# A change to a kernel

A Trainium2 kernel in raw Bass. Each change is traced through the code before it is run; then its result is given, and at the end why.

## The kernel

This version passes the check below. Parts that the changes do not touch are left out, as marked.

~~~python
import math
from contextlib import ExitStack
from itertools import islice
import concourse.bass as bass
from concourse import mybir
def rgcn_residual_layernorm(nc, x, src, dst, etype, w_all, b1, b2, out):
    f32, f32r, bf16, i32 = mybir.dt.float32, mybir.dt.float32r, mybir.dt.bfloat16, mybir.dt.int32
    ALU, ACT, AX = mybir.AluOpType, mybir.ActivationFunctionType, mybir.AxisListType
    N, D = x.shape
    E = src.shape[0]
    Q = w_all.shape[0]
    R = Q // 2 - 1
    P = 128
# ... lines 14 to 37 stand in the diff
    RAW_USES = [len(range(s, RT, NRAW)) for s in range(NRAW)]
    IDX_CUT = (RT + 1) // 2
    STEPS = 2 * T
    BANKS = 4
    CJ = 10
    CHUNKS = EJ // CJ
    ROOT1 = R // 2
    MEAN1 = R
    ROOT2 = R + 1
    MEAN2 = Q - 1
    NEAR = 5
    EPS = 1e-5
    assert T % 2 == 0 and STEPS % BANKS == 0 and EJ % CJ == 0 and CHUNKS < STEPS and R == 8 and T == 10
    ctx = ExitStack()
    with ctx:
        def sb(name, shape, dt=f32):
            return ctx.enter_context(nc.sbuf_tensor(name, shape, dt))
        def sem(name):
            return ctx.enter_context(nc.semaphore(name))
        y = nc.dram_tensor("y", (R * N, D), f32).ap()
        table = nc.dram_tensor("edge_table", (P * COLS, 2), i32).ap()
        h_high = sb("h_high", [P, K, T * P], f32r)
        h_low = sb("h_low", [P, K, T * P], f32r)
        w_high = sb("w_high", [P, 2, K, HALF], f32r)
        w_low = sb("w_low", [P, 2, K, HALF], f32r)
        w_raw = sb("w_raw", [P, K, HALF])
        y_stage = sb("y_stage", [P, BANKS, HALF])
        one_hot = sb("one_hot", [P, 2, BT, P], f32r)
        bias = sb("bias", [P, 2, D])
        edges = sb("edges", [P, COLS, 2], i32)
        dst_local = sb("dst_local", [P, R, BT * T])
        bucket_gid = sb("bucket_gid", [P, R, BT * T], i32)
        bucket_base = sb("bucket_base", [P, R, BT * T])
        inv_count = sb("inv_count", [P, NB])
        index_a = sb("index_a", [P, IDX_CUT], i32)
        index_b = sb("index_b", [P, RT - IDX_CUT], i32)
# ... lines 74 to 76 left out
        before = sb("before", [P, P], bf16)
# ... lines 78 to 85 left out
        payload = sb("payload", [EP, EJ, 2], i32)
        position = sb("position", [EP, EJ], i32)
        dl_bf = sb("dl_bf", [EP, EJ], bf16)
        key_bf = sb("key_bf", [EP, EJ], bf16)
        small = sb("small", [P, 4, NB])
        small_bf = sb("small_bf", [P, 3, NB], bf16)
        edge_i = sb("edge_i", [EP, 4, EJ], i32)
        top = nc.sbuf_base if isinstance(nc.sbuf_base, int) else nc.sbuf_base()
        region = sb("region", [P, (T + NRAW + 2 * NSPLIT + 2) * D])
        base = -(-top // 32) * 32
        def at(name, shape, dt, offset):
            return nc.alloc_sbuf_tensor_at(name, shape, dt, offset=base + offset * 4)
        A0, G0, X0 = 0, T * D, (T + NRAW + 2 * NSPLIT) * D
        acc = at("acc", [P, T, D], f32, A0)
        raw = at("raw", [P, NRAW, D], f32, G0)
        g_high = at("g_high", [P, NSPLIT, D], f32r, G0 + NRAW * D)
        g_low = at("g_low", [P, NSPLIT, D], f32r, G0 + (NRAW + NSPLIT) * D)
        x_rows = at("x_rows", [P, 2, D], f32, X0)
        is_key = at("is_key", [EP, NB, EJ], bf16, G0)
        assert NB * EJ * 2 <= (NRAW + 2 * NSPLIT) * D * 4
# ... lines 106 to 113 stand in the diff
        agg = ctx.enter_context(nc.psum_tensor("agg", [P, 2, 2, 512], f32))
        def turned(n, hh, t):
# ... lines 116 to 121 stand in the diff
        x_loaded = [sem(f"x_loaded{s}") for s in range(2)]
        bias_loaded = sem("bias_loaded")
        table_cleared = sem("table_cleared")
        dve_step = sem("dve_step")
        pool_step = sem("pool_step")
# ... lines 127 to 132 left out
        table_loaded = sem("table_loaded")
# ... lines 134 to 146 left out
        raw_loaded = [sem(f"raw_loaded{s}") for s in range(NRAW)]
        high_ready = sem("high_ready")
        low_ready = sem("low_ready")
# ... lines 150 to 152 left out
        residual_loaded = [sem(f"residual_loaded{s}") for s in range(2)]
# ... lines 154 to 158 left out
        out_stored = sem("out_stored")
# ... lines 160 to 180 left out
        def averaging(g, r, n):
            def actions(s):
                todo = [("sum", g, r, t) for t in range(T) if s == 2 + (4 * t + 3) // 5]
                if s >= T:
                    todo.append(("average", g + 1, 0, s - T))
                if s > T:
                    todo.append(("turn", n, None, s - T - 1))
                return todo
            return actions
        def completing(s):
# ... lines 191 to 205 left out
        def _(sp):
            def load_unit(q, h):
                u = unit(q, h)
                if not (isinstance(q, int) and u == 0):
                    sp.wait_ge(w_high_ready, u)
                    sp.wait_ge(w_low_ready, u)
                w = w_all[bass.ds(q, 1), :, h * HALF:(h + 1) * HALF].rearrange("o (k p) n -> p (o k) n", p=P)
                sp.dma_start(w_raw[:], w).then_inc(w_loaded, 16)
# ... lines 214 to 220 stand in the diff
                    store_y(yc, r, s)
                    if s == 8:
                        load_unit(q + 1, 0)
                    if s == 14:
                        load_unit(q + 1, 1)
            def load_x(t):
# ... lines 227 to 234 stand in the diff
                sp.dma_start(edge_i[:, n, :], a.rearrange("(p j) -> p j", p=EP)).then_inc(keys_loaded, 16)
            load_x(2)
            load_x(3)
            load_unit(0, 1)
            for n, b in enumerate((b1, b2)):
                sp.dma_start(bias[:, n, :], b.rearrange("(o n) -> o n", o=1).to_broadcast([P, D]))\
                    .then_inc(bias_loaded, 16)
            sp.wait_ge(consts_set, 1)
            sp.dma_start(table.rearrange("(p c) w -> p (c w)", p=P),
                         edges[:].rearrange("p c w -> p (c w)")).then_inc(table_cleared, 16)
            for s in range(STEPS):
# ... lines 246 to 252 left out
                if s == STEPS - 1:
                    sp.dma_start(y[0:N, :], x).then_inc(x_copied, 16)
            with sp.Fori(1, ROOT1) as q:
                relation(q, q, q + 1)
            load_unit(ROOT1 + 1, 0)
# ... lines 258 to 263 stand in the diff
            load_unit(ROOT2, 0)
# ... lines 265 to 271 stand in the diff
            for t in range(T):
# ... lines 273 to 279 stand in the diff
                        load_unit(ROOT2 + 2, 0)
                    if s == 14:
                        load_unit(ROOT2 + 2, 1)
            with sp.Fori(2, R) as r:
# ... lines 284 to 290 stand in the diff
            steps = [0]
            def link(ins):
                steps[0] += 1
                ins.then_inc(pool_step, 1)
                pool.wait_ge(pool_step, steps[0])
            pool.memset(edges[:, :, 0], R * N)
            link(pool.memset(edges[:, :, 1], -1))
            pool.memset(before[:], 1.0)
            pool.memset(ones[:], 1.0)
            pool.memset(eps[:], EPS)
            pool.iota(column_i[:], [[1, P]], base=0, channel_multiplier=0)
            pool.iota(bucket_gid[:].rearrange("p r (t b) -> p r t b", b=BT),
                      [[T * P, R], [P, T], [0, BT]], base=0, channel_multiplier=0)
            link(pool.memset(identity[:], 0.0))
            pool.affine_select(out=identity[:], in_=identity[:], compare_op=ALU.not_equal, fill=1.0, base=0,
                               pattern=[[-1, P]], channel_multiplier=1)
            link(pool.affine_select(out=before[:], in_=before[:], compare_op=ALU.is_gt, fill=0.0, base=0,
                                    pattern=[[1, P]], channel_multiplier=-1))
            pool.nop().then_inc(consts_set, 1)
            row_limit = pool.to_reg(R * N - 1)
            def low_of_unit(q, h):
                u = unit(q, h)
                pool.wait_ge(w_high_ready, u + 1)
                pool.tensor_tensor(w_low[:, h], w_raw[:], w_high[:, h].bitcast(f32), ALU.subtract)\
# ... lines 315 to 321 stand in the diff
                n = buf.shape[1]
                pool.tensor_copy(buf[:], edges[:, bass.ds(r * RT + first, n), 0]).then_inc(index_loaded, 1)
                wait_both(index_loaded, count)
            def wait_y(layer, r):
                for s in range(BANKS):
                    pool.wait_ge(y_stored[s], 16 * (STEPS // BANKS) * (stored_before(layer, r) + 1))
            def gather(g, r, i, written, following):
                slot = i % NRAW
                prev = i - NRAW if i >= NRAW else max(range(slot, RT, NRAW)) - RT
                wait_both(low_ready, NRAW + RT * g + prev + 1)
                if i == NRAW + 1:
                    load_index(1, r, 2 * g + 2)
                if i == IDX_CUT + NRAW + 1 and following is not None:
                    load_index(0, following, 2 * g + 3)
                col = index_a[:, i:i + 1] if i < IDX_CUT else index_b[:, i - IDX_CUT:i - IDX_CUT + 1]
                pool.indirect_dma_start(raw[:, slot, :], None, y[0:written * N, :],
# ... lines 338 to 345 stand in the diff
                with pool.If(n > 0):
                    pool.wait_ge(low_ready, NRAW + RT * g)
                    wait_y(layer, R - 1)
                    with pool.Fori(0, n) as i:
                        pool.wait_ge(spill_added[layer], NB * i + 1)
                        pool.tensor_copy(spill_index[:], edges[:, bass.ds(i + MAIN, 1), 0])\
                            .then_inc(spill_copied[layer], 1)
                        wait_both(spill_copied[layer], i + 1)
                        pool.indirect_dma_start(raw[:, 0, :], None, y,
                                                bass.IndirectOffsetOnAxis(ap=spill_index[:], axis=0),
# ... lines 356 to 359 left out
            for u in range(1, NEAR):
                low_of_unit(u // 2, u % 2)
            pool.wait_ge(table_cleared, 16)
            pool.wait_ge(positions_ready, 1)
            for j in range(EJ):
                pool.indirect_dma_start(table, bass.IndirectOffsetOnAxis(ap=position[:, j:j + 1], axis=0),
                                        payload[:, j, :], None).then_inc(scattered, 16)
# ... lines 367 to 386 stand in the diff
                pool.tensor_tensor(x_rows[:, t % 2, :], x_rows[:, t % 2, :], bias[:, 1, :], ALU.add)\
                    .then_inc(x_biased, 1)
            with pool.Fori(1, R - 2) as r:
# ... lines 390 to 398 stand in the diff
        @block.scalar
        def _(act):
            def high_of_unit(q, h):
                u = unit(q, h)
# ... lines 403 to 406 left out
            def high_of_tile(g, i):
                slot = i % NRAW
                act.wait_ge(raw_loaded[slot], 16 * (RAW_USES[slot] * g + i // NRAW + 1))
                prev = i - NSPLIT if i >= NSPLIT else max(range(SLOT[i], RT, NSPLIT)) - RT
                act.wait_ge(tile_used, NSPLIT + RT * g + prev + 1)
                act.activation(g_high[:, SLOT[i], :], raw[:, slot, :], ACT.Copy).then_inc(high_ready, 1)
            def bucket(g, t):
                for i in range(FIRST[t], END[t]):
# ... lines 415 to 422 left out
            def relu(t):
                act.wait_ge(bucket_added, 2 + T * (R - 1) + t + 1)
                act.wait_ge(root_kept, STEPS + T + t + 1)
                act.activation(acc[:, t, :], acc[:, t, :], ACT.Relu).then_inc(relu_done, 1)
            def stage_y(yc, k, s, bank):
# ... lines 428 to 430 left out
                act.activation(y_stage[:, s % BANKS, :], prod[:, bank, 0:HALF], ACT.Copy)\
                    .then_inc(y_staged, 1)
            def matrix(q, yc, bank, actions=lambda s: [], more=True, spilled=None, ahead=False, high_at=1):
                cut = SPILL_STEP[spilled[0]] if spilled else -1
                order = [(s, a) for s in range(STEPS) for a in actions(s) if a[0] != "turn"]
                ready = n = 0
                for s in range(STEPS):
                    sums = sum(a[0] != "turn" for a in actions(s))
                    turns = [a for a in actions(s) if a[0] == "turn"]
                    n += sums
                    if not ahead or ready == 0:
                        for m in range(ready, n):
                            bucket(order[m][1][1], order[m][1][3])
                        ready = n
                    if yc is not None:
                        stage_y(yc, STEPS * q + s, s, bank(s))
                    for _, turn, _, t in turns:
                        if turn == 2:
                            relu(t)
                    if ahead and sums:
                        last = min(n + 1, len(order))
                        last -= last > n and s <= cut < order[n][0]
                        for m in range(ready, last):
                            bucket(order[m][1][1], order[m][1][3])
                        ready = last
                    for _, turn, _, t in turns:
                        high_of_turn(turn, t)
                    if s == high_at:
                        high_of_unit(q, 1)
                    if s == 11 and more:
                        high_of_unit(q + 1, 0)
                    if s == cut:
                        high_spilled(*spilled)
            def high_spilled(layer, g):
                act.wait_ge(positions_ready, 1)
                n = act.value_load(spill_n[0:1, 0:1], min_val=0, max_val=SPILL)
                with act.If(n > 0):
                    act.wait_ge(tile_used, NSPLIT + RT * g)
                    with act.Fori(0, n) as i:
                        act.wait_ge(spill_loaded[layer], i * 16 + 16)
                        act.activation(g_high[:, 0, :], raw[:, 0, :], ACT.Copy).then_inc(spill_high[layer], 1)
                        for t in range(T):
                            act.wait_ge(spill_turned[layer], i * T + t + 1)
                            act.activation(g_high[:, 1, :].rearrange("p (c n) -> p c n", c=2),
                                           prod[:, 0:2, 0:HALF], ACT.Copy).then_inc(spill_turned_high[layer], 1)
# ... lines 476 to 479 left out
            matrix(0, 0, banks(0), turning_x)
            with act.Fori(1, ROOT1) as q:
                matrix(q, q, banks(0))
            high_of_unit(ROOT1, 1)
            high_of_unit(ROOT1 + 1, 0)
            with act.Fori(ROOT1 + 1, R - 1) as q:
                matrix(q, q - 1, banks(0), two_relations(2 * q - 2 * ROOT1 - 2, 0))
            matrix(R - 1, R - 2, banks(0, True), averaging(R - 4, None, 1), ahead=True, high_at=4)
            matrix(MEAN1, None, None, completing, spilled=(0, R - 1), ahead=True)
            matrix(ROOT2, None, None, last_turn)
            matrix(ROOT2 + 1, R - 1, banks(2))
            with act.Fori(2, R - 1) as r:
                matrix(r + ROOT2, stored_before(1, r), banks(2), one_relation(r + R - 2, None))
            matrix(MEAN2 - 1, 2 * R - 3, banks(2, True), averaging(2 * R - 3, None, 3), ahead=True, high_at=4)
            matrix(MEAN2, None, None, finishing, more=False, spilled=(1, 2 * R - 1), high_at=0)
# ... lines 495 to 499 left out
        def _(pe):
# ... lines 501 to 505 left out
            def product(q, h, t, bank):
                n = K * 3
                for k in range(K):
                    for left, right in ((h_high, w_high), (h_high, w_low), (h_low, w_high)):
                        n -= 1
                        mm = pe.matmul(prod[:, bank, 0:HALF], left[:, k, t * P:(t + 1) * P], right[:, h, k, :],
                                       start=(k == 0 and left is h_high and right is w_high), stop=(n == 0))
# ... lines 513 to 522 left out
                product(q, h, t, bank).then_inc(prod_done, 1)
            def bucket(g, t):
                par = t % 2
                pe.wait_ge(bucket_added, T * g + t + 1)
                pe.wait_ge(one_hot_ready, T * g + t + 1)
# ... lines 528 to 539 stand in the diff
                pe.matmul(agg[:, 1, 0, 0:NB], before[0:EP, :], small_bf[0:EP, 1, :], start=True, stop=True)\
                    .then_inc(rows_summed, 1)
            def sum_flags():
                pe.wait_ge(flags_counted, 1)
                pe.matmul(agg[:, 1, 0, 0:1], before[0:EP, :], small_bf[0:EP, 2, 0:1], start=True, stop=True)
                pe.matmul(agg[:, 1, 1, 0:1], ones[0:EP, :], small_bf[0:EP, 2, 0:1], start=True, stop=True)\
                    .then_inc(flags_summed, 1)
            def sum_spilled(layer, g):
                kept_steps = STEPS * (1 + 2 * layer) + SPILL_STEP[layer] + 1
                q = (MEAN1, MEAN2)[layer]
                pe.wait_ge(positions_ready, 1)
                n = pe.value_load(spill_n[0:1, 0:1], min_val=0, max_val=SPILL)
                def sum_bucket(i, key):
                    pe.wait_ge(spill_low[layer], i + 1)
                    pe.wait_ge(spill_hot[layer], i * NB + key + 1)
                    for part in (g_high, g_low):
                        for c in range(2):
                            mm = pe.matmul(agg[:, 0, c, 0:HALF], one_hot[:, 0, 0, :],
                                           part[:, 0, c * HALF:(c + 1) * HALF],
                                           start=part is g_high, stop=part is g_low, skip_group_check=True)
                    mm.then_inc(spill_summed[layer], 1)
                with pe.If(n > 0):
# ... lines 562 to 565 left out
                    with pe.Fori(0, n) as i:
                        for t in range(T):
                            sum_bucket(i, t)
                            pe.wait_ge(spill_averaged[layer], i * T + t + 1)
                            for c in range(K):
                                mm = pe.transpose(prod[:, c // 3, c % 3 * P:(c % 3 + 1) * P],
                                                  x_rows[:, 0, c * P:(c + 1) * P], identity[:])
                            mm.then_inc(spill_turned[layer], 1)
                            pe.wait_ge(spill_turned_low[layer], i * T + t + 1)
                            for h in range(2):
                                for k in range(K):
                                    cut = slice(k * P, (k + 1) * P)
                                    for left, right in ((g_high, w_high), (g_high, w_low), (g_low, w_high)):
                                        mm = pe.matmul(prod[:, 2 + h, 0:HALF], left[:, 1, cut], right[:, h, k, :],
                                                       start=(k == 0 and left is g_high and right is w_high),
                                                       stop=(k == K - 1 and left is g_low))
# ... lines 582 to 586 left out
            def turn(n, t):
                if n == 0:
                    pe.wait_ge(x_loaded[t % 2], 16 * (t // 2 + 1))
# ... lines 590 to 610 left out
            def kept(base, before, n=None, turning=False):
                def free(s):
                    wait = [(h_low_ready, 2 * T * n + 2 * s + 2)] if n is not None and s < T else []
# ... lines 614 to 619 left out
            def matrix(q, bank, free, actions=lambda s: [], spilled=None, middle=None):
                for s in range(STEPS):
                    if s == STEPS - 2 and middle:
                        middle()
                    step(q, s, bank(s), free(s))
                    for what, a, _, t in actions(s):
                        if what == "turn":
                            turn(a, t)
                        else:
                            bucket(a, t)
                    if spilled and s == SPILL_STEP[spilled[0]]:
                        sum_spilled(*spilled)
# ... lines 632 to 641 left out
            for s in range(STEPS):
                step(ROOT1, s, s % BANKS, [(y_staged, STEPS * ROOT1 - BANKS + s + 1) if s < BANKS
                                           else (root_kept, s - BANKS + 1)])
                if s < CHUNKS:
                    pe.wait_ge(hot_ready, s + 1)
                    for j in range(CJ):
                        e = s * CJ + j
                        mm = pe.matmul(agg[:, 0, 0, 0:NB], dst_hot[:, s % 2, j, :], is_key[:, :, e],
                                       start=(e == 0), stop=(e == EJ - 1))
                    mm.then_inc(chunk_counted, 1)
            pe.wait_ge(root_kept, STEPS)
            with pe.Fori(ROOT1 + 1, R - 1) as q:
                matrix(q, banks(0), staged(q - 1), two_relations(2 * q - 2 * ROOT1 - 2, 0))
            matrix(R - 1, banks(0, True), staged(R - 2, True), averaging(R - 4, None, 1))
            matrix(MEAN1, banks(2, True), kept(STEPS, (y_staged, STEPS * (R - 1)), 1, True), completing,
                   spilled=(0, R - 1))
            matrix(ROOT2, banks(2), kept(2 * STEPS, (root_kept, 2 * STEPS), 2), last_turn)
            matrix(ROOT2 + 1, banks(2), lambda s: [(root_kept, 3 * STEPS - BANKS + s + 1)] if s < BANKS
                   else staged(R - 1)(s))
            with pe.Fori(2, R - 1) as r:
                matrix(r + ROOT2, banks(2), staged(stored_before(1, r)), one_relation(r + R - 2, None))
            matrix(MEAN2 - 1, banks(2, True), staged(2 * R - 3, True), averaging(2 * R - 3, None, 3))
            matrix(MEAN2, banks(2), kept(3 * STEPS, (y_staged, 2 * STEPS * (R - 1)), 3), finishing,
                   spilled=(1, 2 * R - 1))
        @block.vector
        def _(dve):
            steps = [0]
            def link(ins):
                steps[0] += 1
                ins.then_inc(dve_step, 1)
                dve.wait_ge(dve_step, steps[0])
            def low_of_unit(u, h=None):
                dve.wait_ge(w_high_ready, u + 1)
                if isinstance(u, int) and u == NEAR:
                    dve.wait_ge(w_low_ready, u)
                h = h if h is not None else u % 2
                dve.tensor_tensor(w_low[:, h], w_raw[:], w_high[:, h].bitcast(f32), ALU.subtract)\
                    .then_inc(w_low_ready, 1)
            def low_of_half(u, t, psum):
# ... lines 681 to 683 left out
                low = h_low[:, k:k + 3, t * P:(t + 1) * P]
                dve.wait_ge(h_high_ready, u + 1)
                dve.tensor_tensor(low, psum, high, ALU.subtract).then_inc(h_low_ready, 1)
            def keep(k, t, h, bank, plus):
                dve.wait_ge(prod_done, k + 1)
                a = acc[:, t, h * HALF:(h + 1) * HALF]
                if plus is None:
                    ins = dve.tensor_copy(a, prod[:, bank, 0:HALF])
                else:
                    b = a if plus == "acc" else bias[:, 0, h * HALF:(h + 1) * HALF]
                    ins = dve.tensor_tensor(a, prod[:, bank, 0:HALF], b, ALU.add)
                ins.then_inc(root_kept, 1)
            def prepare(g, r, t):
                par = t % 2
                dve.wait_ge(tile_used, NSPLIT + RT * g + (END[t - 2] if t >= 2 else END[T - 2 + t] - RT))
                for i in range(FIRST[t], END[t]):
                    ins = dve.tensor_scalar(one_hot[:, par, i - FIRST[t], :], column[:],
                                            dst_flat[:, bass.ds(r * BT * T + i, 1)], None, ALU.is_equal)
# ... lines 702 to 709 stand in the diff
                dve.scalar_tensor_tensor(a, agg[:, t % 2, :, 0:HALF], inv_count[:, bass.ds(r * T + t, 1)], a,
                                         ALU.mult, ALU.add).then_inc(bucket_added, 1)
            def average(g, t):
                n = 1 if g < R else 3
                dve.wait_ge(tile_used, NSPLIT + RT * g + END[t])
                if t >= 2:
                    dve.wait_ge(transposed, 2 * T * n + 2 * (t - 1))
                dve.tensor_scalar(x_rows[:, t % 2, :].rearrange("p (c n) -> p c n", c=2),
                                  agg[:, t % 2, :, 0:HALF], inv_count[:, t:t + 1], None, ALU.mult)\
# ... lines 719 to 725 left out
            def matrix(q, actions, keep_step=None, more=True, spilled=None, after=None, low_at=2):
                cut = SPILL_STEP[spilled[0]] if spilled else -1
                order = [(s, a[1:]) for s in range(STEPS) for a in actions(s) if a[0] != "turn"]
                ready = n = 0
                def prepare_next():
                    prepare(*order[n][1])
                    return n + 1
                for s in range(STEPS):
                    if keep_step and order[0][0] == s == 0:
                        ready = prepare_next()
                    if keep_step:
                        keep_step(s)
                    for what, *a in actions(s):
                        if what == "turn":
                            low_of_turn(a[0], a[2])
                            continue
                        ahead = n + 1 < len(order) and not (s <= cut < order[n + 1][0])
                        for m in range(ready, n + 1 + ahead):
                            prepare(*order[m][1])
                        ready = n + 1 + ahead
                        n += 1
                        if what == "average":
                            average(a[0], a[2])
                        else:
                            if keep_step:
                                dve.wait_ge(root_kept, STEPS * (1 if q == MEAN1 else 3) + (s if q == MEAN1 else a[2]) + 1)
# ... lines 752 to 758 stand in the diff
                        ready = prepare_next()
                    if after:
                        after(s)
            def add_spilled(layer, g):
                n = dve.value_load(spill_n[0:1, 0:1], min_val=0, max_val=SPILL)
                def shift_and_sum(i, key):
                    dve.wait_ge(spill_shifted[layer], i * (NB + 1) + key + 1)
                    dve.tensor_scalar(one_hot[:, 0, 0, :], column[:], spill_gid[:], None,
                                      ALU.is_equal).then_inc(spill_hot[layer], 1)
                    dve.wait_ge(spill_hot[layer], i * NB + key + 1)
                    dve.tensor_scalar(spill_gid[:], spill_gid[:], float(-P), None, ALU.add)\
                        .then_inc(spill_shifted[layer], 1)
                    dve.wait_ge(spill_summed[layer], i * NB + key + 1)
                with dve.If(n > 0):
                    dve.wait_ge(tile_used, NSPLIT + RT * g)
# ... lines 774 to 777 left out
                    with dve.Fori(0, n) as i:
                        dve.tensor_copy(spill_gid[:], edges[:, bass.ds(i + MAIN, 1), 1])\
                            .then_inc(spill_shifted[layer], 1)
                        dve.wait_ge(spill_high[layer], i + 1)
                        dve.tensor_tensor(g_low[:, 0, :], raw[:, 0, :], g_high[:, 0, :].bitcast(f32),
                                          ALU.subtract).then_inc(spill_low[layer], 1)
                        for t in range(T):
                            shift_and_sum(i, t)
                            dve.tensor_scalar(x_rows[:, 0, :].rearrange("p (c n) -> p c n", c=2),
                                              agg[:, 0, :, 0:HALF], inv_count[:, t:t + 1], None, ALU.mult)\
                                .then_inc(spill_averaged[layer], 1)
                            dve.wait_ge(spill_turned_high[layer], i * T + t + 1)
                            dve.tensor_tensor(g_low[:, 1, :].rearrange("p (c n) -> p c n", c=2),
                                              prod[:, 0:2, 0:HALF],
                                              g_high[:, 1, :].rearrange("p (c n) -> p c n", c=2).bitcast(f32),
                                              ALU.subtract).then_inc(spill_turned_low[layer], 1)
                            dve.wait_ge(spill_multiplied[layer], i * T + t + 1)
                            a = acc[:, t, :].rearrange("p (c n) -> p c n", c=2)
                            dve.tensor_tensor(a, prod[:, 2:4, 0:HALF], a, ALU.add).then_inc(spill_added[layer], 1)
                            if t < T - 1:
                                dve.wait_ge(spill_added[layer], i * NB + t + 2)
                        with dve.Fori(1, R) as r:
                            for t in range(T):
                                shift_and_sum(i, r * T + t)
                                a = acc[:, t, :].rearrange("p (c n) -> p c n", c=2)
                                dve.scalar_tensor_tensor(a, agg[:, 0, :, 0:HALF],
                                                         inv_count[:, bass.ds(r * T + t, 1)], a,
                                                         ALU.mult, ALU.add).then_inc(spill_added[layer], 1)
# ... lines 806 to 811 stand in the diff
            dve.memset(go_on[:], 1.0)
            low_of_unit(0)
            for t in range(4):
# ... lines 815 to 830 stand in the diff
            link(dve.scalar_tensor_tensor(KEY, TYPE, float(T), TILE, ALU.mult, ALU.add))
            link(dve.tensor_copy(key_bf[:], KEY))
            for b in range(0, NB, SEG):
                link(dve.tensor_tensor(is_key[:, b:b + SEG, :], key_bf[:].unsqueeze(1).to_broadcast([EP, SEG, EJ]),
                                       small_bf[0:EP, 0, b:b + SEG].unsqueeze(2).to_broadcast([EP, SEG, EJ]),
                                       ALU.is_equal))
                for t in islice(turns, next(turns_after)):
                    low_of_turn(0, t)
                link(dve.tensor_reduce(small[0:EP, 0, b:b + SEG], is_key[:, b:b + SEG, :], axis=AX.X, op=ALU.add))
                for t in islice(turns, next(turns_after)):
                    low_of_turn(0, t)
            dve.tensor_copy(small_bf[0:EP, 1, :], small[0:EP, 0, :]).then_inc(rows_counted, 1)
            dve.wait_ge(rows_summed, 1)
            link(dve.tensor_scalar(small[0:EP, 1, :], agg[0:EP, 1, 0, 0:NB], -1.0, None, ALU.add))
            for b in range(0, NB, SEG):
                link(dve.tensor_tensor_scan(ranks[:].rearrange("p b j -> p (b j)"),
                                            go_on[:].rearrange("p b j -> p (b j)"),
                                            is_key[:, b:b + SEG, :].rearrange("p b j -> p (b j)"),
                                            0.0, ALU.mult, ALU.add))
                for c in range(SEG):
                    ins = dve.scalar_tensor_tensor(ranks[:, c, :], ranks[:, c, :], small[0:EP, 1, b + c:b + c + 1],
                                                   is_key[:, b + c, :], ALU.add, ALU.mult)
                link(ins)
                link(dve.tensor_reduce(RANK if b == 0 else FLAG, ranks[:].rearrange("p b j -> p j b"),
# ... lines 855 to 861 stand in the diff
            link(dve.scalar_tensor_tensor(MPOS, TILE, float(BT * P), MPOS, ALU.mult, ALU.add))
# ... lines 863 to 869 stand in the diff
            dve.tensor_scalar(small[0:EP, 2, 0:1], agg[0:EP, 1, 0, 0:1], float(MAIN * P - 1), None, ALU.add)
            link(dve.tensor_scalar(small[:, 3, 0:1], agg[:, 1, 1, 0:1], float(P - 1), None, ALU.add))
            link(dve.tensor_copy(spill_n[:], small[:, 3, 0:1]))
            link(dve.tensor_scalar(spill_n[:], spill_n[:], LOG_P, None, ALU.arith_shift_right))
            link(dve.scalar_tensor_tensor(SPOS, SPOS, small[0:EP, 2, 0:1], MPOS, ALU.add, ALU.subtract))
            link(dve.tensor_tensor(SPOS, SPOS, FLAG, ALU.mult))
            link(dve.tensor_tensor(SPOS, SPOS, MPOS, ALU.add))
            link(dve.tensor_copy(INT[3], SPOS))
            dve.tensor_scalar(INT[0], INT[3], P - 1, None, ALU.bitwise_and)
            link(dve.tensor_scalar(INT[1], INT[3], LOG_P, None, ALU.arith_shift_right))
            dve.tensor_copy(TILE, INT[0])
            link(dve.tensor_copy(DL, INT[1]))
            link(dve.scalar_tensor_tensor(SPOS, TILE, float(COLS), DL, ALU.mult, ALU.add))
            link(dve.tensor_copy(position[:], SPOS))
            dve.nop().then_inc(positions_ready, 1)
            for u in range(NEAR, unit(ROOT1, 1)):
                low_of_unit(u)
            dve.wait_ge(transposed, 2 * T)
            dve.wait_ge(bias_loaded, 32)
            def one_hot_chunk(c):
                if c >= 2:
                    dve.wait_ge(chunk_counted, c - 1)
                dve.tensor_tensor(dst_hot[:, c % 2], column[0:EP, :].unsqueeze(1).to_broadcast([EP, CJ, P]),
                                  dl_bf[:, c * CJ:(c + 1) * CJ].unsqueeze(2).to_broadcast([EP, CJ, P]),
                                  ALU.is_equal).then_inc(hot_ready, 1)
            one_hot_chunk(0)
            for s in range(STEPS):
# ... lines 897 to 899 left out
                if s == 2:
                    low_of_unit(unit(ROOT1, 1))
                if s == 12:
                    low_of_unit(unit(ROOT1 + 1, 0))
                if s == CHUNKS:
                    dve.wait_ge(chunk_counted, CHUNKS)
                    link(dve.tensor_scalar(inv_count[:], agg[:, 0, 0, 0:NB], 1.0, None, ALU.max))
# ... lines 907 to 923 stand in the diff
                    dve.wait_ge(transposed, 6 * T)
                    dve.wait_ge(h_stored, 16 * T)
                keep(STEPS * ROOT2 + s, s % T, s // T, banks(2)(s), plus=None)
                if s == 2:
                    low_of_unit(unit(ROOT2, 1))
                if s == 12:
                    low_of_unit(unit(ROOT2 + 1, 0))
            dve.wait_ge(root_kept, 3 * STEPS)
            for t in range(T):
                dve.wait_ge(x_biased, t + 1)
                dve.tensor_tensor(acc[:, t, :], acc[:, t, :], x_rows[:, t % 2, :], ALU.add)\
                    .then_inc(residual_added, 1)
                if t == 1:
                    low_of_unit(unit(ROOT2 + 1, 1))
                if t == 6:
                    low_of_unit(unit(ROOT2 + 2, 0))
# ... lines 940 to 946 stand in the diff
                dve.tensor_scalar(acc[:, t, :], acc[:, t, :], moments[:, t % 2, 0:1], std[:, t % 2, 1:2],
                                  ALU.subtract, ALU.mult).then_inc(normed, 1)
            def keep_mean2(s):
                dve.wait_ge(bucket_added, 2 + T * (2 * R - 1) + (s - T + 1 if s >= T else 0))
                keep(STEPS * MEAN2 + s, s % T, s // T, banks(2)(s), plus="acc")
            def layer_norm(s):
                t = s - T
                if t >= 0:
                    dve.wait_ge(root_kept, 3 * STEPS + s + 1)
                    dve.bn_stats(stats[:, t % 2, 0, :], acc[:, t, 0:HALF])
                    link(dve.bn_stats(stats[:, t % 2, 1, :], acc[:, t, HALF:D]))
# ... lines 958 to 961 left out
            matrix(MEAN2, finishing, keep_mean2, more=False, spilled=(1, 2 * R - 1), after=layer_norm, low_at=1)
# ... lines 963 to 980 left out
~~~

## The check

Each version is built for the chip and then run in the instruction-level simulator with its race detector on. The run must end, and the outputs must be finite and agree with the reference within bounds. A version can fail by a data race, a semaphore race, a deadlock, NaN or inf, wrong values, a read of memory that it has not written, or a refusal by the build. The simulator fills memory that was never written with NaN and refuses most reads of bytes that still belong to an earlier tile. The race detector takes semaphore waits and drains, with what follows from them, as order. Queue order serves between TensorE's matmuls and transposes, except in the row-tile case below; on another engine it does not order a compute instruction's write after an earlier compute instruction's read, whatever the distance. It also counts as data races, when nothing orders them, two engines on one PSUM bank and 32-partition quadrant, reads included; two matmuls from different row tiles of one tiling mode into one bank and quadrant; and two Pool instructions in which different Q7 cores both read or both write the same 16 partitions, the cores being counted from each operand's start partition. A wait on an engine's compute instruction covers its earlier compute instructions. Most reads of SBUF or PSUM bytes last written under another tensor's name are refused, padding included.

## Change 1, to the kernel above

~~~diff
--- before.py
+++ after.py
@@ -14,24 +14,27 @@
     K = D // P
     HALF = D // 2
     T = -(-N // P)
-    ROWS = [min(P, N - t * P) for t in range(T)]
+    NT = -(-N // T)
+    ROWS = [min(NT, N - t * NT) for t in range(T)]
     LOG_P = P.bit_length() - 1
     EP = max(p for p in range(1, P + 1) if E % p == 0)
     EJ = E // EP
     NB = R * T
     SEG = 2 * T
-    def bucket_tiles(t):
-        mean = ROWS[t] * E / N / R
-        return math.ceil((mean + 3 * math.sqrt(mean)) / P)
-    BT = bucket_tiles(0)
-    BT_LAST = bucket_tiles(T - 1)
-    assert all(bucket_tiles(t) == BT for t in range(T - 1)) and BT_LAST <= BT
-    RT = BT * (T - 1) + BT_LAST
+    MEAN_EDGES = NT * E / N / R
+    HALVES = math.ceil((MEAN_EDGES + 3 * math.sqrt(MEAN_EDGES)) / (P // 2))
+    CAPACITY = HALVES * P // 2
+    BT = (HALVES + 1) // 2
+    RT = BT * T
+    DIV_SHIFT = 17
+    DIV = -(-2 ** DIV_SHIFT // NT)
+    assert HALVES % 2 == 1 and all(d * DIV >> DIV_SHIFT == d // NT for d in range(N)) and N * DIV < 2 ** 24
     MAIN = R * RT
     SPILL = -(-E // P)
     COLS = MAIN + SPILL
     FIRST = [BT * t for t in range(T)]
     END = FIRST[1:] + [RT]
+    FOLDED = [e - 1 for e in END]
     SLOT = [i % BT for i in range(RT)]
     NSPLIT = BT
     NRAW = 6
@@ -106,8 +109,8 @@
         ranks = at("ranks", [EP, SEG, EJ], f32, A0)
         go_on = at("go_on", [EP, SEG, EJ], bf16, A0 + SEG * EJ)
         EF = A0 + -(-SEG * EJ * 3 // 16) * 8
-        edge_f = at("edge_f", [EP, 12, EJ], f32, EF)
-        assert EF + 12 * EJ <= T * D
+        edge_f = at("edge_f", [EP, 11, EJ], f32, EF)
+        assert EF + 11 * EJ <= T * D
         dst_hot = at("dst_hot", [EP, 2, CJ, P], bf16, X0)
         assert 2 * CJ * P * 2 <= 2 * D * 4
         prod = ctx.enter_context(nc.psum_tensor("prod", [P, BANKS, 512], f32))
@@ -116,6 +119,7 @@
             return agg[:, t % 2, hh, 0:HALF] if n == 0 else prod[:, hh, 0:HALF]
         consts_set = sem("consts_set")
         keys_loaded = sem("keys_loaded")
+        x_cleared = sem("x_cleared")
         x_copied = sem("x_copied")
         relu_done = sem("relu_done")
         h_stored = sem("h_stored")
@@ -214,7 +218,7 @@
             def store_y(yc, r, s):
                 h, t = divmod(s, T)
                 sp.wait_ge(y_staged, STEPS * yc + s + 1)
-                sp.dma_start(y[bass.ds(r * N + t * P, ROWS[t]), h * HALF:(h + 1) * HALF],
+                sp.dma_start(y[bass.ds(r * N + t * NT, ROWS[t]), h * HALF:(h + 1) * HALF],
                              y_stage[0:ROWS[t], s % BANKS, :]).then_inc(y_stored[s % BANKS], 16)
             def relation(q, yc, r):
                 for s in range(STEPS):
@@ -227,8 +231,9 @@
                 if t >= 2:
                     sp.wait_ge(transposed, 2 * (t - 1))
                 sp.dma_start(x_rows[0:ROWS[t], t % 2, :],
-                             x[t * P:t * P + ROWS[t], :]).then_inc(x_loaded[t % 2], 16)
+                             x[t * NT:t * NT + ROWS[t], :]).then_inc(x_loaded[t % 2], 16)
             load_unit(0, 0)
+            sp.wait_ge(x_cleared, 1)
             load_x(0)
             load_x(1)
             for n, a in enumerate((dst, etype, src)):
@@ -258,6 +263,11 @@
             sp.wait_ge(scattered, 16 * EJ)
             sp.dma_start(edges[:].rearrange("p c w -> p (c w)"),
                          table.rearrange("(p c) w -> p (c w)", p=P)).then_inc(table_loaded, 16)
+            sp.wait_ge(table_loaded, 16)
+            fold = table.rearrange("(p c) w -> p c w", p=P)[0:P // 2]
+            for r in range(R):
+                columns = slice(r * RT + FOLDED[0], r * RT + RT, BT)
+                sp.dma_start(edges[P // 2:P, columns, :], fold[:, columns, :]).then_inc(table_loaded, 16)
             load_unit(ROOT1 + 1, 1)
             with sp.Fori(ROOT1 + 1, R) as q:
                 relation(q, q - 1, q)
@@ -265,7 +275,7 @@
             load_unit(ROOT2, 1)
             for t in range(T):
                 sp.wait_ge(relu_done, t + 1)
-                sp.dma_start(y[t * P:t * P + ROWS[t], :], acc[0:ROWS[t], t, :]).then_inc(h_stored, 16)
+                sp.dma_start(y[t * NT:t * NT + ROWS[t], :], acc[0:ROWS[t], t, :]).then_inc(h_stored, 16)
             load_unit(ROOT2 + 1, 0)
             load_unit(ROOT2 + 1, 1)
             sp.wait_ge(transposed, 4 * T)
@@ -273,7 +283,7 @@
                 if t >= 2:
                     sp.wait_ge(residual_added, t - 1)
                 sp.dma_start(x_rows[0:ROWS[t], t % 2, :],
-                             x[t * P:t * P + ROWS[t], :]).then_inc(residual_loaded[t % 2], 16)
+                             x[t * NT:t * NT + ROWS[t], :]).then_inc(residual_loaded[t % 2], 16)
                 for s in (2 * t, 2 * t + 1):
                     store_y(R - 1, 1, s)
                     if s == 4:
@@ -284,7 +294,7 @@
                 relation(r + ROOT2, stored_before(1, r), r)
             for t in range(T):
                 sp.wait_ge(normed, t + 1)
-                sp.dma_start(out[t * P:t * P + ROWS[t], :], acc[0:ROWS[t], t, :]).then_inc(out_stored, 16)
+                sp.dma_start(out[t * NT:t * NT + ROWS[t], :], acc[0:ROWS[t], t, :]).then_inc(out_stored, 16)
             sp.wait_ge(out_stored, 16 * T)
         @block.gpsimd
         def _(pool):
@@ -315,7 +325,7 @@
                     .then_inc(w_low_ready, 1)
             def wait_both(semaphore, value):
                 value = value if isinstance(value, int) else pool.snap(pool.to_reg(value))
-                pool.wait_ge(table_loaded, 16)
+                pool.wait_ge(table_loaded, 16 * (1 + R))
                 pool.wait_ge(semaphore, value)
             def load_index(part, r, count):
                 buf, first = ((index_a, 0), (index_b, IDX_CUT))[part]
@@ -338,8 +348,10 @@
                                         bass.IndirectOffsetOnAxis(ap=col, axis=0),
                                         bounds_check=row_limit, oob_is_err=False)\
                     .then_inc(raw_loaded[slot], 16)
-            def gather_relation(g, r, following, written=R):
+            def gather_relation(g, r, following, written=R, low=None):
                 for i in range(RT):
+                    if low and i == low[0]:
+                        low_of_unit(*low[1:])
                     gather(g, r, i, written, following)
             def gather_spilled(layer, g):
                 n = pool.value_load(spill_n[0:1, 0:1], min_val=0, max_val=SPILL)
@@ -367,20 +379,20 @@
             pool.wait_ge(scattered, 16 * EJ)
             pool.wait_ge(chunk_counted, CHUNKS)
             link(pool.memset(raw[:], 0.0))
-            pool.wait_ge(table_loaded, 16)
+            pool.wait_ge(table_loaded, 16 * (1 + R))
             load_index(0, 1, 1)
             pool.wait_ge(x_copied, 16)
             wait_y(0, ROOT1)
             with pool.Fori(0, ROOT1) as g:
                 gather_relation(g, g + 1, g + 2, ROOT1 + 1)
             wait_y(0, ROOT1 + 1)
-            gather_relation(R - 4, R - 3, 0, R - 2)
-            gather_relation(R - 3, 0, R - 2, R - 2)
+            gather_relation(R - 4, R - 3, 0, R - 2, low=(18, MEAN1 - 1, 1))
+            gather_relation(R - 3, 0, R - 2, R - 2, low=(15, MEAN1, 0))
             wait_y(0, R - 2)
-            gather_relation(R - 2, R - 2, R - 1, R - 1)
+            gather_relation(R - 2, R - 2, R - 1, R - 1, low=(18, MEAN1, 1))
             gather_spilled(0, R - 1)
             wait_y(0, R - 1)
-            gather_relation(R - 1, R - 1, 1)
+            gather_relation(R - 1, R - 1, 1, low=(15, ROOT2, 0))
             for t in range(T):
                 pool.wait_ge(residual_loaded[t % 2], 16 * (t // 2 + 1))
                 pool.wait_ge(bias_loaded, 32)
@@ -390,9 +402,9 @@
                 wait_y(1, r)
                 gather_relation(r + R - 1, r, r + 1)
             wait_y(1, R - 2)
-            gather_relation(2 * R - 3, R - 2, 0)
+            gather_relation(2 * R - 3, R - 2, 0, low=(18, MEAN2 - 1, 1))
             pool.wait_ge(h_stored, 16 * T)
-            gather_relation(2 * R - 2, 0, R - 1)
+            gather_relation(2 * R - 2, 0, R - 1, low=(15, MEAN2, 0))
             gather_spilled(1, 2 * R - 1)
             wait_y(1, R - 1)
             gather_relation(2 * R - 1, R - 1, None)
@@ -528,12 +540,13 @@
                 last = END[t] - 1
                 for i in range(FIRST[t], END[t]):
                     pe.wait_ge(low_ready, NRAW + RT * g + i + 1)
-                    for part in (g_high, g_low):
+                    parts = (g_high,) if i in FOLDED else (g_high, g_low)
+                    for part in parts:
                         for c in range(2):
                             mm = pe.matmul(agg[:, par, c, 0:HALF], one_hot[:, par, i - FIRST[t], :],
                                            part[:, SLOT[i], c * HALF:(c + 1) * HALF],
                                            start=(i == FIRST[t] and part is g_high),
-                                           stop=(i == last and part is g_low), skip_group_check=True)
+                                           stop=(i == last and part is parts[-1]), skip_group_check=True)
                     mm.then_inc(tile_used, 1)
             def sum_rows():
                 pe.wait_ge(rows_counted, 1)
@@ -702,8 +715,9 @@
                 ins.then_inc(one_hot_ready, 1)
                 for i in range(FIRST[t], END[t]):
                     dve.wait_ge(high_ready, RT * g + i + 1)
-                    dve.tensor_tensor(g_low[:, SLOT[i], :], raw[:, i % NRAW, :],
-                                      g_high[:, SLOT[i], :].bitcast(f32), ALU.subtract).then_inc(low_ready, 1)
+                    p, low = (P // 2, g_high) if i in FOLDED else (0, g_low)
+                    dve.tensor_tensor(low[p:P, SLOT[i], :], raw[p:P, i % NRAW, :],
+                                      g_high[p:P, SLOT[i], :].bitcast(f32), ALU.subtract).then_inc(low_ready, 1)
             def add(g, r, t):
                 dve.wait_ge(tile_used, NSPLIT + RT * g + END[t])
                 a = acc[:, t, :].rearrange("p (c n) -> p c n", c=2)
@@ -752,7 +766,7 @@
                             add(*a)
                     if s == low_at:
                         low_of_unit(unit(q, 1), 1)
-                    if s == 12 and more:
+                    if s == 12 and more and low_at is not None:
                         low_of_unit(unit(q + 1, 0), 0)
                     if s == cut:
                         add_spilled(*spilled)
@@ -806,6 +820,7 @@
                                 dve.wait_ge(spill_added[layer], i * NB + r * T + t + 2)
                 dve.end_ifs()
             dst_flat = dst_local[:].rearrange("p r i -> p (r i)")
+            dve.memset(x_rows[NT // 32 * 32:P], 0.0).then_inc(x_cleared, 1)
             dve.wait_ge(consts_set, 1)
             link(dve.tensor_copy(column[:], column_i[:]))
             dve.tensor_copy(bucket_base[:], bucket_gid[:])
@@ -815,16 +830,18 @@
                 low_of_turn(0, t)
             turns = iter(range(4, T))
             turns_after = iter((1, 2) * T)
-            F = [edge_f[:, n, :] for n in range(12)]
-            TILE, DL, TYPE, SRC, KEY, ROW, GID, MPOS, CAP, FLAG, RANK, SPOS = F
+            F = [edge_f[:, n, :] for n in range(11)]
+            TILE, DL, TYPE, SRC, KEY, ROW, GID, MPOS, FLAG, RANK, SPOS = F
             INT = [edge_i[:, n, :] for n in range(4)]
             dve.wait_ge(keys_loaded, 48)
-            dve.tensor_scalar(INT[3], INT[0], LOG_P, None, ALU.arith_shift_right)
-            dve.tensor_scalar(position[:], INT[0], P - 1, None, ALU.bitwise_and)
             dve.tensor_copy(TYPE, INT[1])
-            link(dve.tensor_copy(SRC, INT[2]))
-            dve.tensor_copy(TILE, INT[3])
-            link(dve.tensor_copy(DL, position[:]))
+            dve.tensor_copy(SRC, INT[2])
+            link(dve.tensor_copy(DL, INT[0]))
+            link(dve.tensor_scalar(TILE, DL, float(DIV), None, ALU.mult))
+            link(dve.tensor_copy(INT[3], TILE))
+            link(dve.tensor_scalar(INT[3], INT[3], DIV_SHIFT, None, ALU.arith_shift_right))
+            link(dve.tensor_copy(TILE, INT[3]))
+            link(dve.scalar_tensor_tensor(DL, TILE, float(-NT), DL, ALU.mult, ALU.add))
             dve.tensor_copy(dl_bf[:], DL)
             dve.memset(go_on[:, :, 0], 0.0)
             dve.tensor_copy(small_bf[:, 0, :], column[:, 0:NB])
@@ -855,7 +872,6 @@
                                        axis=AX.X, op=ALU.add))
                 if b:
                     link(dve.tensor_tensor(RANK, RANK, FLAG, ALU.add))
-            dve.tensor_scalar(CAP, TILE, float(T - 1), float(-P * (BT - BT_LAST)), ALU.is_equal, ALU.mult)
             dve.scalar_tensor_tensor(ROW, TYPE, float(N), SRC, ALU.mult, ALU.add)
             dve.scalar_tensor_tensor(GID, KEY, float(P), DL, ALU.mult, ALU.add)
             link(dve.tensor_scalar(MPOS, TYPE, float(RT * P), None, ALU.mult))
@@ -863,7 +879,7 @@
             dve.tensor_copy(payload[:, :, 0], ROW)
             dve.tensor_copy(payload[:, :, 1], GID)
             link(dve.tensor_tensor(MPOS, MPOS, RANK, ALU.add))
-            link(dve.scalar_tensor_tensor(FLAG, RANK, float(-BT * P), CAP, ALU.add, ALU.is_ge))
+            link(dve.tensor_scalar(FLAG, RANK, float(CAPACITY), None, ALU.is_ge))
             link(dve.tensor_tensor_scan(SPOS, FLAG, FLAG, 0.0, ALU.add, ALU.max))
             dve.tensor_copy(small_bf[0:EP, 2, 0:1], SPOS[:, EJ - 1:EJ]).then_inc(flags_counted, 1)
             dve.wait_ge(flags_summed, 1)
@@ -907,17 +923,17 @@
                     link(dve.reciprocal(inv_count[:], inv_count[:]))
                     dve.nop().then_inc(bucket_added, 2)
                     dve.nop().then_inc(low_ready, NRAW)
-            dve.wait_ge(table_loaded, 16)
+            dve.wait_ge(table_loaded, 16 * (1 + R))
             used = dst_local[:, :, 0:RT]
             link(dve.tensor_copy(used, edges[:, 0:MAIN, 1].rearrange("p (r i) -> p r i", r=R)))
             link(dve.tensor_tensor(used, used, bucket_base[:, :, 0:RT], ALU.subtract))
             with dve.Fori(ROOT1 + 1, R - 1) as q:
                 matrix(q, two_relations(2 * q - 2 * ROOT1 - 2, 2 * q - 2 * ROOT1 - 1))
-            matrix(R - 1, averaging(R - 4, R - 3, 1), low_at=7)
+            matrix(R - 1, averaging(R - 4, R - 3, 1), low_at=None)
             def keep_mean1(s):
                 dve.wait_ge(bucket_added, 2 + T * (R - 2) + (s - T + 1 if s >= T else 0))
                 keep(STEPS * MEAN1 + s, s % T, s // T, banks(2, True)(s), plus="acc")
-            matrix(MEAN1, completing, keep_mean1, spilled=(0, R - 1))
+            matrix(MEAN1, completing, keep_mean1, spilled=(0, R - 1), low_at=None)
             for s in range(STEPS):
                 if s == 0:
                     low_of_turn(2, T - 1)
@@ -940,7 +956,7 @@
             dve.wait_ge(residual_added, T)
             with dve.Fori(2, R - 1) as r:
                 matrix(r + ROOT2, one_relation(r + R - 2, r - 1), low_at=5)
-            matrix(MEAN2 - 1, averaging(2 * R - 3, R - 2, 3), low_at=7)
+            matrix(MEAN2 - 1, averaging(2 * R - 3, R - 2, 3), low_at=None)
             def norm(t):
                 dve.wait_ge(std_ready, t + 1)
                 link(dve.reciprocal(std[:, t % 2, 1:2], std[:, t % 2, 0:1]))
~~~

### Trace

**Step 1, the hunks in order.**
- Sizes: `NT`, `HALVES`, `CAPACITY`, `BT`, `RT = BT*T`, `DIV`, `FOLDED`; `ROWS` becomes even.
- `edge_f` goes from 12 to 11 rows (CAP dropped).
- New semaphore `x_cleared`.
- `store_y`, `load_x`, the h store, the residual load and the out store use `t * NT`; SP waits `x_cleared`.
- SP waits `table_loaded` 16, then issues R folding DMAs into `edges[64:128]`.
- Pool: `table_loaded` waits become `16*(1+R)`; `gather_relation` gets `low`, six calls use it.
- PE `bucket`: folded tiles multiply only `g_high`.
- DVE `prepare`: folded tiles write the low part into `g_high[64:128]`.
- DVE `matrix`: `low_at=None` drops two weight units; used for R-1, MEAN1, MEAN2-1.
- DVE: memset of `x_rows`; tile/row division; CAP and FLAG; `table_loaded` wait.

**Step 2, numbers.** R = 8, T = 10, STEPS = 20. `prod[:, c // 3, ...]` over c < K fits K = 6, D = 768, HALF = 384. The call points 15 and 18 and the odd `HALVES` fit HALVES = 5, so BT = 3, RT = 30, CAPACITY = 320, FOLDED = 2, 5, ..., 29. T = 10 bounds N to 1153..1280, so NT is 116..128. The shape itself is not printed; CAP and BT_LAST suggest a short last tile, so NT < 128.

**Step 3, division.** `TILE = DL * DIV` stays under 2^24 by the assert, so fp32 is exact. It is copied to `INT[3]`, shifted by 17, copied back, and `DL = TILE * -NT + DL`. Every one of these is linked, and the link on `DL` covers the unlinked TYPE and SRC copies. `INT[3]` shifting in place is element for element. `position` is no longer borrowed and is written later by `tensor_copy(position[:], SPOS)`. Does GID still match the bases? `GID = KEY*P + DL` and bucket_gid steps by P per tile, so dst_local = DL < NT. Consistent.

**Step 4, positions.** Ranks 0..127 of a bucket fall in its first column, 128..255 in its second, 256..319 in partitions 0..63 of its third; `FLAG` at rank >= 320 sends the rest to spill columns. Partitions 64..127 of each bucket's third column therefore hold only the -1 and R*N fillers. FLAG's earlier read, `RANK + FLAG`, is linked before the rewrite.

**Step 5, folding DMAs.** For r = 0 columns 2, 5, .., 29; for r = 7 columns 212, .., 239, all below MAIN = 240. Does a fold write race the full load? `sp.wait_ge(table_loaded, 16)` stands between them. The eight DMAs touch disjoint columns and only read `table`. Readers wait 144, the sum of all nine, so no partial count passes. A leading dimension of 64 partitions is used on both sides; partitions come from dim 0. The index and gid copies in `load_index` and `dst_local` follow the 144 wait.

**Step 6, folded tile through the engines.** Tile 2, slot 2: the gather brings 128 rows of raw except the fillers, upper rows repeating the lower. ACT writes `g_high[:, 2]` rounded. DVE waits `high_ready`, then computes raw minus g_high on partitions 64..127 in place. Both inputs and the output start at 64, one quadrant, and the fp32 two-input form has no two-port mode. PE waits `low_ready` before reading, and ACT's next write of slot 2 waits `tile_used` for i-3. One-hot is equal in both halves, so the sum is high plus low. `start` falls on tile 0 of the bucket and `stop` on `parts[-1]` of tile 2. Order and value both hold.

**Step 7, wrap with RT = 20.** RT is 30, so for the raw slot of i = 0 prev = 24-30 = -6, waiting for tile 24 of the former relation; i = 1 gives -5, tile 25. RAW_USES are 5, 5, 5, 5, 5, 5. `load_index(1)` at i = 7 comes after `low_ready` has covered all older gathers from `index_b`; `load_index(0)` at i = 22 waits tile 16, past index_a's fifteen columns. g_low slots 0 and 1 are guarded through ACT's wait on tile i-3. Counts close.

**Step 8, x_rows padding.** The memset covers partitions 96..127 for NT 116..127, and the first loads cover 0..NT-1. SP waits `x_cleared`, so the overlap is ordered, and PE inherits it through `x_loaded`. dst_hot later overwrites X0, but `average` rewrites all 128 partitions under x_rows before the next transpose; the residual add finds padding from there. With NT = 128 the memset slice would be empty, which the printed lines do not settle.

**Step 9, who makes each w_low.** Dropped from DVE: units 15, 16, 17, 18, 33, 34. Added on Pool: (7,1) = 15, (8,0) = 16, (8,1) = 17, (9,0) = 18, (16,1) = 33, (17,0) = 34. The sets match. Two engines now alternate on `w_low_ready`: is an increment unordered? `load_unit` waits `w_low_ready >= u` before w_raw is refilled, ACT follows the load, and each low waits `w_high_ready >= u + 1`. So increments go one at a time. DVE's explicit wait at NEAR has no twin at u = 19 or 35, but the same chain orders them. ACT's reuse wait in `high_of_unit` is left out.

**Step 10, can Pool block a cycle at unit 15?** Before i = 18 of g = 4, gather 17 needs tile 11, bucket 3. ACT makes high 15 at s = 4, after buckets 0..3. Bucket 6 is needed by PE at s = 7, and half 1 starts at s = 10, and Pool issues the low part ahead of both. SP's load of (8,0) at s = 8 waits unit 15, which depends on neither that load nor later stores.

**Step 11, units 16 to 18.** Unit 16 stands before i = 15 of g = 5: gather 14 needs tile 8, bucket 2, prepared by DVE at s = 11; ACT's high comes at s = 11 after bucket 2. SP blocks at s = 14 for (8,1) until then, and ACT's staging at s = 13 needs store 9, already past. Unit 17: ACT at s = 1, before bucket 6 is due. Unit 18 comes after `gather_spilled`; ACT makes its high at s = 11. Body of `completing` is left out, but `keep_mean1` puts relation g = 6 in the first ten steps, which fits.

**Step 12, units 33 and 34.** These repeat the averaging pattern of units 15 and 16, with ACT `high_at=4` and s = 11. Unit 35 stays on DVE with `low_at=1`, after SP has seen count 35. No cycle appears.

**Step 13, weighing.** No fault was followed to a failure. The riskiest new access is DVE's in-place write of `g_high[64:128]`, closed by `high_ready` before it and `low_ready` before PE. The remaining risk is the shared `w_low_ready` and Pool's added blocking, both closed by the SP-ACT chain. The forecast is a pass.

Verdict before the run: it passes the check (chance of passing: 77 in 100).

### Result

The version passed the check.

## Why change 1 passed

A near version failed with a data race:

~~~text
RaceCondition: Serialization hazard (Pool instruction with Q7 core 0 writing SBUF partitions 96-111 then Pool instruction with Q7 core 6 writing SBUF partitions 96-111): the earlier instruction is Pool instruction #5 and engine Pool is only synchronized with Pool instructions through #4 when the current instruction issues; two Q7 cores both reading, or both writing, the same 16 SBUF partitions at the same time can corrupt data and hang the Pool engine (seen on trn2 hardware). Make the Pool engine wait for the earlier instruction's completion before it issues the current one.
Earlier instruction:
[cut]
~~~

From that version to this one:

~~~diff
--- before.py
+++ after.py
@@ -304,5 +304,4 @@
                 ins.then_inc(pool_step, 1)
                 pool.wait_ge(pool_step, steps[0])
-            pool.memset(x_rows[NT // 32 * 32:P], 0.0).then_inc(x_cleared, 1)
             pool.memset(edges[:, :, 0], R * N)
             link(pool.memset(edges[:, :, 1], -1))
@@ -822,4 +821,5 @@
                 dve.end_ifs()
             dst_flat = dst_local[:].rearrange("p r i -> p (r i)")
+            dve.memset(x_rows[NT // 32 * 32:P], 0.0).then_inc(x_cleared, 1)
             dve.wait_ge(consts_set, 1)
             link(dve.tensor_copy(column[:], column_i[:]))
~~~

The place most easily broken is the clearing of the padding rows. `x_rows[NT // 32 * 32:P]` does not start at partition 0, and this version clears it with `dve.memset(x_rows[NT // 32 * 32:P], 0.0).then_inc(x_cleared, 1)`. VectorE has no Q7 cores, so the rule about two cores on the same 16 partitions cannot apply there. `sp.wait_ge(x_cleared, 1)` orders the loads after the clear.

The near version issued the same memset from Pool, with `pool.memset(edges[:, :, 0], R * N)` next and no wait between. The cores are counted from each operand's start. With a start of 96, core 0 writes 96-111; the `edges` memset starts at 0, so core 6 writes 96-111. That is the message's pair of cores. It names the earlier instruction only as Pool instruction #5, but the moved memset is the one printed Pool instruction whose operand starts at 96, and the `edges` memset is the next one to write 96-111. The bytes differ; the shared partitions are the hazard, which the message states, and queue order does not remove it. The increment of `x_cleared` made SP wait, not Pool.

The two `edges` memsets that remain on Pool both start at 0, so each core keeps its own 16 partitions.

On a chip. No chip run of this version is shown, and a pass in the simulator leaves that open.

The trace in hindsight. The forecast was right.

Step 8 came nearest: it followed the clear through `x_cleared`, `x_loaded` and the later rewrite of `x_rows`. It did not ask why VectorE issues that memset, and step 13 named the `g_high[64:128]` write as riskiest, so the Q7 rule was never tested.

Step 8 left `NT = 128` open. The near message shows a write from partition 96, which gives NT 96..127, and T = 10 narrows this to 116..127. The guess NT < 128 in step 2 therefore holds. HALVES = 5 in step 2 was inferred. Step 9 left the ACT reuse wait unseen, and step 11 rested on the left-out `completing`; the pass found no fault there.

To carry over. When a change adds a Pool instruction on a tile slice that does not start at partition 0, recount the Q7 cores from that start against the Pool neighbours, and look for a Pool wait between them or an engine without Q7 cores.
